# A change to a kernel

A Trainium2 kernel in Tile. Each change is traced through the code before it is run; then its result is given, and at the end why.

## The inputs

From the reference program:

~~~python
kernel_name = 'mk_seq_preln_d1_jaxref_r4_3aadac'
_drawn_inputs = setup_inputs
def setup_inputs(seed: int=0):
    np.random.seed(seed)
    _w = jnp.asarray
    def _L0_attn_setup():
        import jax, jax.numpy as jnp
        import numpy as np
        B, S, D = (4, 256, 512)
        H, G = (16, 2)
        HD = D // H
        def rotate_half(x):
            x1, x2 = (x[..., :x.shape[-1] // 2], x[..., x.shape[-1] // 2:])
            return jnp.concatenate([-x2, x1], axis=-1)
        key = jax.random.key(seed)
        ks = jax.random.split(key, 9)
        scale = 0.02
        return {'x': jax.random.normal(ks[0], (B, S, D), jnp.float32), 'wq': jax.random.normal(ks[1], (D, D), jnp.float32) * scale, 'bq': jnp.zeros((D,), jnp.float32), 'wk': jax.random.normal(ks[2], (D, G * HD), jnp.float32) * scale, 'bk': jnp.zeros((G * HD,), jnp.float32), 'wv': jax.random.normal(ks[3], (D, G * HD), jnp.float32) * scale, 'bv': jnp.zeros((G * HD,), jnp.float32), 'wo': jax.random.normal(ks[4], (D, D), jnp.float32) * scale, 'bo': jnp.zeros((D,), jnp.float32)}
    _L0_attn_in = _L0_attn_setup()
    def _L0_ffn_setup():
        import jax, jax.numpy as jnp
        import numpy as np
        E4M3_MAX = 448.0
        def _quant_e4m3(t):
            amax = jnp.max(jnp.abs(t)).astype(jnp.float32)
            scale = jnp.maximum(amax / E4M3_MAX, 1e-12)
            fp8 = (t.astype(jnp.float32) / scale).astype(jnp.float8_e4m3fn)
            return (fp8, scale)
        def _scaled_mm(a_fp8, b_fp8, sa, sb):
            acc = jnp.matmul(a_fp8.astype(jnp.float32), b_fp8.astype(jnp.float32))
            return (acc * (sa * sb)).astype(jnp.bfloat16)
        key = jax.random.key(seed)
        k1, k2 = jax.random.split(key)
        x = jax.random.normal(k1, (4, 512, 512), dtype=jnp.bfloat16)
        weight = (jax.random.normal(k2, (512, 512), dtype=jnp.bfloat16) * 0.02).astype(jnp.bfloat16)
        return {'x': x, 'weight': weight}
    _L0_ffn_in = _L0_ffn_setup()
    _d = {'L0_attn_x': _L0_attn_in['x'], 'L0_attn_wq': _L0_attn_in['wq'], 'L0_attn_bq': _L0_attn_in['bq'], 'L0_attn_wk': _L0_attn_in['wk'], 'L0_attn_bk': _L0_attn_in['bk'], 'L0_attn_wv': _L0_attn_in['wv'], 'L0_attn_bv': _L0_attn_in['bv'], 'L0_attn_wo': _L0_attn_in['wo'], 'L0_attn_bo': _L0_attn_in['bo'], 'L0_ffn_weight': _L0_ffn_in['weight']}
    _x0 = _d['L0_attn_x']
    _d['L0_attn_x'] = jax.random.normal(jax.random.fold_in(jax.random.key(seed), 1), (2, 2048, 512), dtype=_x0.dtype)
    del _x0
    return _d
def setup_inputs(seed=0):
    import zlib
    import numpy as np
    out = dict(_drawn_inputs(seed))
    spreads = {'L0_attn_bq': (0.0, 0.8),
     'L0_attn_bk': (0.0, 0.8),
     'L0_attn_bv': (0.0, 0.1),
     'L0_attn_bo': (0.0, 0.1)}
    factors = {'L0_attn_wq': 8.0, 'L0_attn_wk': 8.0, 'L0_attn_wv': 8.0}
    for name, (base, spread) in spreads.items():
        noise = np.random.default_rng([zlib.crc32(name.encode()), seed]).standard_normal(out[name].shape)
        drawn = base * np.exp(spread * noise) if base else spread * noise
        out[name] = jnp.asarray(drawn.astype(out[name].dtype))
    for name, factor in factors.items():
        out[name] = (out[name] * factor).astype(out[name].dtype)
    return out
~~~

## The kernel

This version passes the check below.

~~~python
from contextlib import ExitStack
import concourse.bass as bass
import concourse.tile as tile
from concourse import bass_isa, mybir
from concourse._compat import with_exitstack
from concourse.masks import make_identity
F32 = mybir.dt.float32
F32R = mybir.dt.float32r
BF16 = mybir.dt.bfloat16
U32 = mybir.dt.uint32
AF = mybir.ActivationFunctionType
ALU = mybir.AluOpType
AX = mybir.AxisListType
P = 128
HEADS = 16
GROUPS = 2
HD = 32
TB = 512
NT = TB // P
EPS = 1e-5
E4M3_MAX = 448.0
@with_exitstack
def preln_attn_fp8_ffn_kernel(
    ctx: ExitStack,
    tc: tile.TileContext,
    x: bass.AP,
    wq: bass.AP,
    bq: bass.AP,
    wk: bass.AP,
    bk: bass.AP,
    wv: bass.AP,
    bv: bass.AP,
    wo: bass.AP,
    bo: bass.AP,
    w_ffn: bass.AP,
    cos_t: bass.AP,
    sin_t: bass.AP,
    rot_t: bass.AP,
    out: bass.AP,
):
    nc = tc.nc
    B, S, D = x.shape
    NB = S // TB
    NTS = S // P
    NKB = S // TB
    DC = D // P
    NBLK = B * NB
    QUADS = HEADS // 4
    KD = GROUPS * HD
    SCALE = 1.0 / HD
    HB = 256
    HT = HB // P
    HALVES = TB // HB
    ROUND = 4
    ROUNDS = NTS // ROUND
    LEAD = 4
    ON_PE, ON_DVE, OTHER = "PE", "DVE", "other"
    LATER = "later"
    BACK = HB
    const = ctx.enter_context(tc.tile_pool(name="const", bufs=1))
    xpool = ctx.enter_context(tc.tile_pool(name="x", bufs=3))
    keys = ctx.enter_context(tc.tile_pool(name="keys", bufs=1))
    wide = ctx.enter_context(tc.tile_pool(name="wide", bufs=1))
    ppool = ctx.enter_context(tc.tile_pool(name="p", bufs=4))
    papool = ctx.enter_context(tc.tile_pool(name="pa", bufs=5))
    w2 = ctx.enter_context(tc.tile_pool(name="w2", bufs=6))
    cs = ctx.enter_context(tc.tile_pool(name="cs", bufs=1))
    small = ctx.enter_context(tc.tile_pool(name="small", bufs=4))
    dram = ctx.enter_context(tc.tile_pool(name="dram", bufs=1, space=bass.MemoryType.DRAM))
    ps_t = ctx.enter_context(tc.tile_pool(name="ps_t", bufs=1, space=bass.MemoryType.PSUM))
    ps_s = ctx.enter_context(tc.tile_pool(name="ps_s", bufs=1, space=bass.MemoryType.PSUM))
    ps_av = ctx.enter_context(tc.tile_pool(name="ps_av", bufs=1, space=bass.MemoryType.PSUM))
    def t2(name, dtype=F32):
        return w2.tile([P, TB], dtype, tag="w2", name=name)
    spread = [0]
    S_BANKS = 3
    s_next = [0]
    lent = [S_BANKS - 1]
    def s_bank():
        if s_next[0] == lent[0]:
            s_next[0] = (s_next[0] + 1) % S_BANKS
        tag = f"s{s_next[0]}"
        s_next[0] = (s_next[0] + 1) % S_BANKS
        return tag
    def bank(name, dtype=F32):
        shape = [P, TB * 4 // mybir.dt.size(dtype)] if dtype != F32 else [P, TB]
        if attending[0]:
            if lent[0] is None:
                lent[0] = s_next[0]
            return ps_s.tile(shape, dtype, tag=f"s{lent[0]}", name=name)
        if name[:2] in ("pk", "pq"):
            pool, tag = (ps_av, "av") if name[1] == "k" else (ps_s, f"s{S_BANKS - 1}")
            return pool.tile(shape, dtype, tag=tag, name=name)
        spread[0] += 1
        return ps_t.tile(shape, dtype, tag="EO"[spread[0] % 2], name=name)
    def give_back():
        if attending[0]:
            lent[0] = None
    x_in = x.rearrange("b (n t p) d -> (b n) p t d", t=NT, p=P)
    y_out = out.rearrange("b (n t p) d -> (b n) p t d", t=NT, p=P)
    def load_x(n, name):
        t = xpool.tile([P, NT, D], F32, tag="x", name=f"x_{name}_{n}")
        nc.sync.dma_start(t, x_in[n])
        return t
    x_kv = {0: load_x(0, "kv")}
    wkv_sb = const.tile([P, DC, 2 * KD], F32, tag="wkv", name="wkv_sb")
    nc.scalar.dma_start(wkv_sb[:, :, :KD], wk.rearrange("(c p) n -> p c n", p=P))
    nc.scalar.dma_start(wkv_sb[:, :, KD:], wv.rearrange("(c p) n -> p c n", p=P))
    bkv_sb = const.tile([2 * KD, 1], F32, tag="bkv", name="bkv_sb")
    bq_sb = const.tile([P, DC], F32, tag="bq", name="bq_sb")
    with nc.allow_non_contiguous_dma(reason="biases onto partitions"):
        nc.scalar.dma_start(bkv_sb[:KD], bk.rearrange("(p o) -> p o", o=1))
        nc.scalar.dma_start(bkv_sb[KD:], bv.rearrange("(p o) -> p o", o=1))
    rot_sb = const.tile([P, P], F32, tag="rot", name="rot_sb")
    nc.scalar.dma_start(rot_sb, rot_t)
    attending = [False]
    def load_tables(n):
        blk = n % NB
        if attending[0]:
            csb = cs.tile([P, 2, TB], F32, tag="cs", name=f"cs_{n}")
        else:
            csb = papool.tile([P, 2, TB], F32, tag="pa", name=f"cs_{n}")
        nc.sync.dma_start(csb[:, 0, :], cos_t[:, blk * TB : (blk + 1) * TB])
        nc.sync.dma_start(csb[:, 1, :], sin_t[:, blk * TB : (blk + 1) * TB])
        return csb
    tables = {0: load_tables(0)}
    x_kv[1] = load_x(1, "kv")
    wq_sb = const.tile([P, DC, D], F32, tag="wq", name="wq_sb")
    nc.scalar.dma_start(wq_sb, wq.rearrange("(c p) n -> p c n", p=P))
    with nc.allow_non_contiguous_dma(reason="biases onto partitions"):
        nc.scalar.dma_start(bq_sb, bq.rearrange("(c p) -> p c", p=P))
    tables[1] = load_tables(1)
    x_kv[2] = load_x(2, "kv")
    wo_sb = const.tile([P, DC, D], F32, tag="wo", name="wo_sb")
    bo_sb = const.tile([P, D], F32, tag="bo", name="bo_sb")
    ident = const.tile([P, P], F32, tag="ident", name="ident")
    make_identity(nc, ident)
    ident_bf = const.tile([P, P], BF16, tag="ident_bf", name="ident_bf")
    nc.vector.tensor_copy(ident_bf, ident)
    neg_half = const.tile([P, NT], F32, tag="neg_half", name="neg_half")
    nc.gpsimd.memset(neg_half, -0.5)
    ones = const.tile([P, HD], F32, tag="ones", name="ones")
    nc.gpsimd.memset(ones, 1.0)
    sel = const.tile([P, 4, P], F32R, tag="sel", name="sel")
    nc.gpsimd.memset(sel.bitcast(F32), 0.0)
    for j in range(4):
        nc.gpsimd.memset(sel[j * HD : j * HD + 2, j, :].bitcast(F32), -1.0)
    mrow = const.tile([P, HB], F32R, tag="mrow", name="mrow")
    nc.gpsimd.memset(mrow.bitcast(F32), 0.0)
    def layernorm_stats(src, mean, rstd, name, tiles=range(NT)):
        stats = small.tile([P, NT, 6], F32, tag="stats", name=f"stats_{name}")
        mv = small.tile([P, NT, 2], F32, tag="mv", name=f"mv_{name}")
        for i in tiles:
            yield ON_DVE
            nc.vector.bn_stats(stats[:, i, :], src[:, i, :])
            nc.vector.bn_aggr(mv[:, i, :], stats[:, i, :])
        at = slice(tiles[0], tiles[-1] + 1)
        var = small.tile([P, NT], F32, tag="var", name=f"var_{name}")
        nc.vector.tensor_scalar(var[:, at], mv[:, at, 1], EPS, None, ALU.add)
        nc.vector.tensor_copy(mean[:, at], mv[:, at, 0])
        nc.gpsimd.tensor_tensor(rstd[:, at], var[:, at], neg_half[:, at], ALU.pow)
        if attending[0]:
            yield LATER
    def quantized_scale(amax, scale, inv, name):
        across = bank(f"across_{name}")
        nc.tensor.transpose(across[:1, :P], amax, ident)
        whole = small.tile([1, 1], F32, tag="whole", name=f"whole_{name}")
        nc.vector.tensor_reduce(whole, across[:1, :P], AX.X, ALU.max)
        give_back()
        down = bank(f"down_{name}")
        nc.tensor.matmul(down[:, :1], sel[:1, 0, :].bitcast(F32), whole, start=True, stop=True)
        nc.vector.tensor_scalar(scale, down[:, :1], -1.0 / E4M3_MAX, 1e-12, ALU.mult, ALU.max)
        give_back()
        nc.vector.reciprocal(inv, scale)
    def round_e4m3(dst, v, magic):
        nc.vector.tensor_scalar(
            magic.bitcast(U32), v.bitcast(U32), 0x7F800000, None, ALU.bitwise_and
        )
        nc.vector.tensor_scalar(magic, magic, 2.0**-6, 1.5 * 2.0**20, ALU.max, ALU.mult)
        yield ON_DVE
        nc.vector.tensor_tensor(v, v, magic, ALU.add)
        nc.vector.tensor_tensor(dst, v, magic, ALU.subtract)
    def halves(src, rows, name):
        hi = t2(f"hi_{name}", F32R)
        lo = t2(f"lo_{name}", F32R)
        nc.scalar.copy(hi[:rows], src)
        nc.gpsimd.tensor_tensor(lo[:rows], src, hi[:rows].bitcast(F32), ALU.subtract)
        return hi, lo
    mean1 = const.tile([P, NBLK, NT], F32, tag="mean1", name="mean1")
    rstd1 = const.tile([P, NBLK, NT], F32, tag="rstd1", name="rstd1")
    def normalized(n, xt, xnT, name):
        def normalize(i):
            if attending[0]:
                xn = t2(f"xn_{name}_{i}")
            else:
                xn = ppool.tile([P, 2, TB], F32, tag="p", name=f"xn_{name}_{i}")[:, 0, :]
            nc.vector.tensor_scalar(
                xn,
                xt[:, i, :],
                mean1[:, n, i : i + 1],
                rstd1[:, n, i : i + 1],
                ALU.subtract,
                ALU.mult,
            )
            return xn
        for i in range(0, NT, 2):
            xn = {}
            for h in (i, i + 1):
                yield ON_DVE
                xn[h] = normalize(h)
            for h in (i, i + 1):
                yield ON_PE
                tp = bank(f"tp_{name}_{h}")
                for c in range(DC):
                    nc.tensor.transpose(
                        tp[:, c * P : (c + 1) * P], xn[h][:, c * P : (c + 1) * P], ident
                    )
                nc.scalar.copy(
                    xnT[:, :, h * P : (h + 1) * P], tp.rearrange("p (c t) -> p c t", c=DC)
                )
                give_back()
    def product(dst, lhs, rhs, chunks=DC):
        for c in range(chunks):
            yield ON_PE
            nc.tensor.matmul(dst, lhs(c), rhs(c), start=(c == 0), stop=(c == chunks - 1))
    sign = const.tile([P, 1], F32, tag="sign", name="sign")
    nc.vector.tensor_reduce(sign, rot_sb, AX.X, ALU.add)
    nc.vector.tensor_scalar(sign, sign, -1.0, None, ALU.mult)
    def swapped(q, rows, name):
        t = t2(f"sw_{name}")
        half = HD // 2
        for at in range(0, rows, half):
            to = at ^ half
            nc.sync.dma_start(t[to : to + half, :], q[at : at + half, :])
        return t
    def rotate(t, csb, rows):
        nc.vector.scalar_tensor_tensor(
            t[:rows], t[:rows], sign[:rows], csb[:rows, 1, :], ALU.mult, ALU.mult
        )
    def rotated(q, csb, name):
        yield ON_PE
        r = bank(f"r_{name}")
        nc.tensor.matmul(r, rot_sb, q, start=True, stop=True)
        yield ON_DVE
        u = t2(f"u_{name}")
        nc.vector.tensor_tensor(u, r, csb[:, 1, :], ALU.mult)
        return u
    def rope(dst, q, u, rows, csb):
        nc.gpsimd.tensor_tensor(q[:rows], q[:rows], csb[:rows, 0, :], ALU.mult)
        nc.gpsimd.tensor_tensor(dst, u[:rows], q[:rows], ALU.add)
    stacked = {
        what: keys.tile([P, GROUPS, S], F32R, tag=what, name=what) for what in ("kS", "dkS")
    }
    halves_far = {
        (what, b): dram.tile([KD, 2, S], F32, tag=f"{what}_far_{b}", name=f"{what}_far_{b}")
        for what in ("kS", "dkS")
        for b in range(B)
    }
    vX = {}
    kx = const.tile([KD, BACK + TB], F32, tag="kx", name="kx")
    def stack(dst, src):
        for r, part in enumerate(src):
            nc.sync.dma_start(dst(slice(r * HD, (r + 1) * HD)).bitcast(F32), part)
    def fetch_keys(what, b, g):
        far = halves_far[what, b]
        stack(
            lambda rows: stacked[what][rows, g, :],
            [far[g * HD : (g + 1) * HD, h, :] for h in (0, 0, 1, 1)],
        )
    xnT_far = {
        n: dram.tile([P, DC, TB], F32, tag=f"xnT_far_{n}", name=f"xnT_far_{n}")
        for n in range(1, NBLK)
    }
    def load_xnT(n):
        t = xpool.tile([P, DC, TB], F32, tag="x", name=f"xnT_q_{n}")
        nc.sync.dma_start(t, xnT_far[n])
        return t
    def project_kv(n, xt, xnT, csb):
        b, blk = divmod(n, NB)
        yield from layernorm_stats(xt, mean1[:, n, :], rstd1[:, n, :], f"1_{n}")
        yield from normalized(n, xt, xnT, f"kv_{n}")
        if n > 0:
            nc.sync.dma_start(xnT_far[n], xnT)
        if b not in vX:
            vX[b] = wide.tile([P, NTS, GROUPS, HD], F32, tag="vX", name=f"vX_{b}", bufs=2)
        pk = bank(f"pk_{n}")
        yield from product(pk, lambda c: wkv_sb[:, c, :], lambda c: xnT[:, c, :])
        if blk == 0:
            nc.gpsimd.memset(kx[:, :BACK], 0.0)
        else:
            nc.gpsimd.tensor_copy(kx[:, :BACK], kx[:, TB:])
        kv = t2(f"kv_{n}")
        nc.scalar.activation(kv, pk, AF.Identity, bias=bkv_sb)
        give_back()
        if attending[0]:
            u = swapped(kv, KD, f"k_{n}")
        else:
            u = yield from rotated(kv, csb, f"k_{n}")
        yield ON_PE
        tv = bank(f"tv_{n}")
        for i in range(NT):
            nc.tensor.transpose(tv[:, i * P : (i + 1) * P], kv[:, i * P : (i + 1) * P], ident)
        nc.scalar.copy(
            vX[b][:, blk * NT : (blk + 1) * NT, :, :].rearrange("p i g d -> p i (g d)"),
            tv.rearrange("p (i k) -> p i k", i=NT)[:, :, KD:],
        )
        give_back()
        if attending[0]:
            beside.insert(0, Job(stack_keys(n, kv, u, csb), due=step[0] + 2))
        else:
            yield from stack_keys(n, kv, u, csb)
    def stack_keys(n, kv, u, csb):
        b, blk = divmod(n, NB)
        if attending[0]:
            yield ON_DVE
            rotate(u, csb, KD)
        rope(kx[:, BACK:], kv, u, KD, csb)
        cols = slice(blk * TB, (blk + 1) * TB)
        for what in ("kS", "dkS"):
            yield OTHER
            if what == "kS":
                src = kx[:, BACK:]
            else:
                src = t2(f"dk_{n}")[:KD]
                nc.gpsimd.tensor_tensor(src, kx[:, BACK:], kx[:, :TB], ALU.subtract)
            if attending[0]:
                yield LATER
                yield OTHER
            far = halves_far[what, b]
            for h, part in enumerate(halves(src, KD, f"{what}_{n}")):
                nc.sync.dma_start(far[:, h, cols], part[:KD].bitcast(F32))
            if b == 0:
                far = far.rearrange("(g d) h t -> d h g t", g=GROUPS)
                stack(
                    lambda rows: stacked[what][rows, :, cols],
                    [far[:, h, :, cols] for h in (0, 0, 1, 1)],
                )
        keys_done.add(n)
    keys_done = set()
    q_raw = {}
    def project_q(n, xnT, csb):
        q = wide.tile([P, QUADS, TB], F32, tag="q", name=f"q_{n}", bufs=2)
        for m in range(QUADS):
            pq = bank(f"pq_{n}_{m}")
            yield from product(
                pq, lambda c, m=m: wq_sb[:, c, m * P : (m + 1) * P], lambda c: xnT[:, c, :]
            )
            raw = q[:, m, :]
            nc.scalar.activation(raw, pq, AF.Identity, bias=bq_sb[:, m : m + 1])
            give_back()
            if attending[0]:
                u = swapped(raw, P, f"q_{n}_{m}")
                beside.insert(0, Job(turn(n, m, raw, u, csb), due=step[0] + 2))
            else:
                u = yield from rotated(raw, csb, f"q_{n}_{m}")
                rope(raw, raw, u, P, csb)
                q_raw[n, m] = raw
    def turn(n, m, raw, u, csb):
        yield ON_DVE
        rotate(u, csb, P)
        rope(raw, raw, u, P, csb)
        q_raw[n, m] = raw
    quads = [(n, quad) for n in range(NBLK) for quad in range(QUADS)]
    units = [(k, half) for k in range(len(quads)) for half in range(HALVES)]
    qst = {}
    def stack_queries(k):
        n, quad = quads[k]
        hi, lo = halves(q_raw.pop((n, quad)), P, f"q_{n}_{quad}")
        qst[k] = wide.tile([P, 4, TB], F32R, tag="qst", name=f"qst_{k}", bufs=2)
        far = dram.tile([P, 2, TB], F32, tag=f"q_far_{k % 2}", name=f"q_far_{k}")
        for h, part in enumerate((hi, lo)):
            nc.sync.dma_start(far[:, h, :], part.bitcast(F32))
        far = far.rearrange("(j d) h t -> d h j t", j=4)
        stack(lambda rows: qst[k][rows, :, :], [far[:, h, :, :] for h in (0, 1, 0, 1)])
    def batch(k):
        return quads[k][0] // NB
    def group(k):
        return quads[k][1] // (QUADS // GROUPS)
    split = []
    def split_maxima():
        if split:
            mview, mx = split.pop()
            nc.vector.tensor_tensor(
                mview[:, :, :, 1], mx, mview[:, :, :, 0].bitcast(F32), ALU.subtract
            )
    def scores_for_maxima():
        for u, (k, half) in enumerate(units):
            part = small.tile([P, HT, 4, NKB], F32, tag="part", name=f"part_{u}", bufs=3)
            order = [(i, kb) for i in range(HT) for kb in range(NKB)]
            for i, kb in order if u else sorted(order, key=lambda at: at[1]):
                for j in range(4):
                    s = ps_s.tile([P, TB], F32, tag=s_bank(), name=f"s_{u}_{i}_{kb}_{j}")
                    at = (half * HT + i) * P
                    nc.tensor.matmul(
                        s,
                        qst[k][:, j, at : at + P],
                        stacked["kS"][:, group(k), kb * TB : (kb + 1) * TB],
                        start=True,
                        stop=True,
                    )
                    nc.vector.tensor_reduce(part[:, i, j, kb : kb + 1], s, AX.X, ALU.max)
                    if j == 1:
                        split_maxima()
                        yield u
                if (i, kb) == (HT - 1, NKB - 1):
                    mview = mrow.rearrange("p (i j r) -> p i j r", i=HT, j=4)
                    mx = small.tile([P, HT, 4], F32, tag="mx", name=f"mx_{u}")
                    nc.vector.tensor_reduce(mx, part, AX.X, ALU.max)
                    nc.scalar.copy(mview[:, :, :, 0], mx)
                    split.append((mview, mx))
                yield u
    maxima = {}
    def gather_maxima(u):
        split_maxima()
        tp = ps_s.tile([P, TB], F32, tag=s_bank(), name=f"mtp_{u}")
        for i in range(HT):
            nc.tensor.transpose(
                tp[:, i * P : (i + 1) * P], mrow[:, i * P : (i + 1) * P].bitcast(F32), ident
            )
        mT = wide.tile([P, HB], F32R, tag="mT", name=f"mT_{u}")
        nc.scalar.copy(mT, tp[:, :HB])
        maxima[u] = mT
    mean2 = const.tile([P, NBLK, NT], F32, tag="mean2", name="mean2")
    rstd2 = const.tile([P, NBLK, NT], F32, tag="rstd2", name="rstd2")
    amax2 = const.tile([P, NBLK * NT], F32, tag="amax2", name="amax2")
    y_far = [
        dram.tile([P, NT, D], F32, tag=f"y_far_{n}", name=f"y_far_{n}") for n in range(NBLK - 2)
    ]
    y_near = {}
    def add_bias(xt, i):
        nc.gpsimd.tensor_tensor(xt[:, i, :], xt[:, i, :], bo_sb, ALU.add)
    def add_output(n, xt, attn, i, dims=range(DC)):
        po = bank(f"po_{n}_{i}_{dims[0]}")
        yield from product(
            po,
            lambda c: attn[:, dims[c], i * P : (i + 1) * P],
            lambda c: wo_sb[:, dims[c], :],
            len(dims),
        )
        yield ON_DVE
        nc.vector.tensor_tensor(xt[:, i, :], po, xt[:, i, :], ALU.add)
        give_back()
    def second_norm(n, xt, tiles=range(NT)):
        yield from layernorm_stats(
            xt, mean2[:, n, :], rstd2[:, n, :], f"2_{n}_{tiles[0]}", tiles
        )
        ends = small.tile([P, NT, 2], F32, tag="ends", name=f"ends_{n}_{tiles[0]}")
        for i in tiles:
            for e, op in enumerate((ALU.max, ALU.min)):
                yield ON_DVE
                nc.vector.tensor_reduce(ends[:, i, e : e + 1], xt[:, i, :], AX.X, op)
        at = slice(tiles[0], tiles[-1] + 1)
        yield ON_DVE
        for e in range(2):
            end = ends[:, at, e]
            nc.vector.tensor_tensor(end, end, mean2[:, n, at], ALU.subtract)
            nc.vector.tensor_tensor(end, end, rstd2[:, n, at], ALU.mult)
        nc.vector.tensor_reduce(
            amax2[:, n * NT + tiles[0] : n * NT + tiles[-1] + 1],
            ends[:, at, :],
            AX.X,
            ALU.max,
            apply_absolute_value=True,
        )
    def finish_block(n, attn):
        yield OTHER
        xt = x_res.pop(n)
        for i in range(NT):
            add_bias(xt, i)
            yield from add_output(n, xt, attn, i)
        if n < len(y_far):
            nc.sync.dma_start(y_far[n], xt)
        else:
            y_near[n] = xt
        beside.append(Job(ending(second_norm(n, xt), f"res_{n}")))
        if n == NBLK - 2:
            fetch_y(0, xpool, "x")
            fetch_y(1, wide, "xnT")
            fetch_y(2, wide, "q", bufs=2)
            fetch_y(3, wide, "attn", bufs=2)
    def finish_most(n, xt, attn):
        for i in range(NT):
            add_bias(xt, i)
            yield from add_output(n, xt, attn, i, range(DC - 1))
    def finish_rest(n, xt, attn, half):
        tiles = range(half * HT, (half + 1) * HT)
        for i in tiles:
            yield from add_output(n, xt, attn, i, range(DC - 1, DC))
        beside.append(Job(second_norm(n, xt, tiles)))
        y_near[n] = xt
    def fetch_y(n, pool, tag, **more):
        y_near[n] = pool.tile([P, NT, D], F32, tag=tag, name=f"y_{n}", **more)
        nc.sync.dma_start(y_near[n], y_far[n])
    w_scale = const.tile([P, 1], F32, tag="w_scale", name="w_scale")
    wT = const.tile([P, DC, D], BF16, tag="wT", name="wT")
    def prepare_weight(w_all):
        w = [w_all[:, o, :] for o in range(DC)]
        wmax = small.tile([P, DC], F32, tag="wmax", name="wmax")
        for o in range(DC):
            yield ON_DVE
            nc.vector.tensor_reduce(
                wmax[:, o : o + 1], w[o], AX.X, ALU.max, apply_absolute_value=True
            )
        wmax1 = small.tile([P, 1], F32, tag="wmax1", name="wmax1")
        nc.vector.tensor_reduce(wmax1, wmax, AX.X, ALU.max)
        yield LATER
        yield ON_PE
        inv = const.tile([P, 1], F32, tag="winv", name="winv")
        quantized_scale(wmax1, w_scale, inv, "w")
        for o in range(DC):
            yield ON_DVE
            v = t2(f"w_scaled_{o}")
            nc.vector.tensor_scalar(v, w[o], inv, None, ALU.mult)
            magic = t2(f"w_magic_{o}")
            yield from round_e4m3(w[o], v, magic)
            yield ON_PE
            tp = bank(f"wtp_{o}", BF16)[:, :D].rearrange("p (c t) -> p c t", c=DC)
            for c in range(DC):
                nc.tensor.transpose(tp[:, c, :], w[o][:, c * P : (c + 1) * P], ident_bf)
            nc.scalar.copy(wT[:, :, o * P : (o + 1) * P], tp)
            give_back()
    def run(steps):
        for _ in steps:
            pass
    def wide_block(tag, name, bufs=1):
        return wide.tile([P, DC, TB], F32, tag=tag, name=name, bufs=bufs)
    def together(*runs):
        live = list(runs)
        while live:
            for steps, n in list(live):
                for _ in range(n):
                    if next(steps, "end") == "end":
                        live.remove((steps, n))
                        break
    def first(steps, n):
        for _ in range(n):
            if next(steps, "end") == "end":
                return
            yield
    FRONT = 1 + 3 * NT
    MIDDLE = DC + 1
    QUERIES = DC + 2
    scores = scores_for_maxima()
    PART = HT * 2
    with tc.manual_schedule():
        xnT = {
            0: wide_block("xnT", "xnT_kv_0"),
            1: wide_block("attn", "xnT_kv_1", 2),
            2: wide_block("attn", "xnT_kv_2", 2),
        }
        kv = {n: project_kv(n, x_kv[n], xnT[n], tables[n]) for n in (0, 1)}
        q0 = project_q(0, xnT[0], tables[0])
        run(first(kv[0], FRONT))
        together((kv[0], 1), (first(kv[1], FRONT), 2))
        x_kv[3] = load_x(3, "kv")
        kv[2] = project_kv(2, x_kv[2], xnT[2], load_tables(2))
        queries = first(q0, 1 + QUERIES)
        together((kv[1], 1), (queries, 1), (first(kv[2], FRONT), 2))
        assert (0, 0) in q_raw
        stack_queries(0)
        nc.sync.dma_start(wo_sb, wo.rearrange("(c p) n -> p c n", p=P))
        nc.sync.dma_start(bo_sb, bo.partition_broadcast(P))
        queries = first(q0, QUERIES)
        together((kv[2], 1), (queries, 1))
        kv[3] = project_kv(3, x_kv[3], wide_block("q", "xnT_kv_3", 2), load_tables(3))
        together((first(kv[3], FRONT), 2), (first(scores, PART), 1))
        together((first(kv[3], MIDDLE), 1), (first(scores, PART), 1))
        together((kv[3], 1), (first(scores, PART), 1))
        run(first(scores, PART))
        gather_maxima(0)
    attending[0] = True
    class Job:
        def __init__(self, steps, kind=None, due=0):
            self.steps = steps
            self.due = due
            self.kind = kind
            if kind is None:
                self.step()
        def step(self):
            self.kind = next(self.steps, None)
            if self.kind == LATER:
                self.due = step[0] + 1
                self.kind = next(self.steps)
    step = [0]
    queue = [Job(q0, ON_PE)]
    beside = []
    finishing = []
    attn_of = {}
    def fill(kind, pieces=1):
        for _ in range(pieces):
            able = [
                (jobs, job)
                for jobs, some in ((finishing, 1), (queue, 1), (beside, len(beside)))
                for job in jobs[:some]
                if job.kind in (kind, OTHER) and job.due <= step[0]
            ]
            if able:
                jobs, job = able[0]
                job.step()
                if job.kind is None:
                    jobs.remove(job)
    x_res = {}
    x_taken, x_done, x_asked = [], set(), set()
    def advance():
        for jobs in (queue, beside):
            if jobs:
                jobs[0].step()
                if jobs[0].kind is None:
                    jobs.pop(0)
    def take_x(name):
        while len(x_taken) >= 3 and x_taken[-3] not in x_done:
            advance()
        x_taken.append(name)
    def ending(steps, name):
        yield from steps
        x_done.add(name)
    def later(project, n, x, *makes):
        yield OTHER
        made = [make() for make in makes]
        csb = load_tables(n)
        yield from project(n, x, *made, csb)
    def enqueue(u):
        k, half = units[u]
        n, quad = quads[k]
        if half == 0 and quad == 0:
            if NB + n < NBLK:
                m = NB + n
                take_x(f"kv_{m}")
                make = lambda m=m: wide_block("xnT", f"xnT_kv_{m}")
                steps = later(project_kv, m, load_x(m, "kv"), make)
                queue.append(Job(ending(steps, f"kv_{m}")))
            if n + 1 < NBLK:
                take_x(f"q_{n + 1}")
                steps = later(project_q, n + 1, load_xnT(n + 1))
                queue.append(Job(ending(steps, f"q_{n + 1}")))
            if n == NBLK - 2:
                take_x("w")
                w_all = xpool.tile([P, DC, D], BF16, tag="x", name="w_ffn")
                nc.sync.dma_start(w_all, w_ffn.rearrange("(c p) k -> p c k", p=P))
                queue.append(Job(ending(prepare_weight(w_all), "w")))
        soon = len(queue) <= 2 and u % (QUADS * HALVES) > 0 or n == NBLK - 1
        free = len(x_taken) < 3 or x_taken[-3] in x_done
        if n > 0 and n - 1 not in x_asked and soon and (free or len(queue) <= 1):
            x_asked.add(n - 1)
            take_x(f"res_{n - 1}")
            x_res[n - 1] = load_x(n - 1, "res")
            if n == NBLK - 1:
                take_x(f"res_{n}")
                x_res[n] = load_x(n, "res")
        if n == NBLK - 1 and quad == 3 and half == 0:
            for m, what in ((4, "kS"), (5, "dkS")):
                y_near[m] = stacked[what][:, 0, :].bitcast(F32).rearrange(
                    "p (i d) -> p i d", i=NT
                )
                nc.sync.dma_start(y_near[m], y_far[m])
        if half == 0:
            if k + 1 < len(quads) and k + 1 not in qst:
                while quads[k + 1] not in q_raw:
                    advance()
                stack_queries(k + 1)
            b = batch(k)
            if b + 1 < B and n == (b + 1) * NB - 1:
                if quad == 2:
                    while (b + 2) * NB - 1 not in keys_done:
                        advance()
                    fetch_keys("kS", b + 1, 0)
                    fetch_keys("dkS", b + 1, 0)
            if b > 0 and n == b * NB and quad == 0:
                fetch_keys("kS", b, 1)
                fetch_keys("dkS", b, 1)
    def finish_heads(u, avs):
        k, half = units[u]
        n, quad = quads[k]
        both = w2.tile([P, 2, HB], F32, tag="w2", name=f"both_{u}")
        nc.scalar.copy(both, avs)
        for c in range(HB // P):
            yield ON_DVE
            piece = both[:, 1, c * P : (c + 1) * P]
            nc.vector.reciprocal(piece, piece)
        nc.gpsimd.tensor_tensor(
            attn_of[n][:, quad, half * HB : (half + 1) * HB], both[:, 0, :], both[:, 1, :], ALU.mult
        )
        if n == NBLK - 1:
            if quad == QUADS - 2 and half == HALVES - 1:
                queue.append(Job(finish_most(n, x_res[n], attn_of[n])))
            elif quad == QUADS - 1:
                queue.append(Job(finish_rest(n, x_res[n], attn_of[n], half)))
        elif quad == QUADS - 1 and half == HALVES - 1:
            queue.append(Job(finish_block(n, attn_of.pop(n))))
    def columns(u, chunks, probs, sums, avs):
        k, half = units[u]
        for kc, p in zip(chunks, probs):
            for j in range(4):
                nc.tensor.matmul(
                    avs[j * HD : (j + 1) * HD, 0, :],
                    vX[batch(k)][:, kc, group(k), :],
                    p[:, j, :],
                    start=(kc == 0),
                    stop=(kc == NTS - 1),
                    tile_position=(0, j * HD),
                    skip_group_check=True,
                )
        for i, pa in enumerate(sums):
            for j in range(4):
                nc.tensor.matmul(
                    avs[j * HD : (j + 1) * HD, 1, :],
                    ones,
                    pa[:, j, :],
                    start=False,
                    stop=(chunks[-1] == NTS - 1 and i == len(sums) - 1),
                    tile_position=(0, j * HD),
                    skip_group_check=True,
                )
    def add_pair(u, kc, a, b):
        pa = papool.tile([P, 4, HB], F32, tag="pa", name=f"pa_{u}_{kc}")
        nc.gpsimd.tensor_tensor(pa, a, b, ALU.add)
        return pa
    def probabilities(u, T, kc):
        k, half = units[u]
        if kc < 2:
            for j in range(4):
                nc.tensor.matmul(
                    T[:, j, :],
                    sel[:, j, :],
                    maxima[u],
                    start=(j % 2 == 0),
                    stop=True,
                    skip_group_check=True,
                )
        for j in range(0, 4, 2):
            nc.tensor.matmul(
                T[:, j : j + 2, :],
                stacked["dkS"][:, group(k), kc * P : (kc + 1) * P],
                qst[k][:, j : j + 2, half * HB : (half + 1) * HB],
                start=False,
                stop=True,
                skip_group_check=True,
            )
        p = ppool.tile([P, 4, HB], F32, tag="p", name=f"p_{u}_{kc}")
        nc.scalar.activation(p, T, AF.Exp, scale=SCALE)
        return p
    with tc.manual_schedule():
        for _ in range(LEAD):
            next(scores)
        for u, (k, half) in enumerate(units):
            n, quad = quads[k]
            if half == 0 and quad == 0:
                attn_of[n] = wide.tile(
                    [P, QUADS, TB], F32, tag="attn", name=f"attn_{n}", bufs=2
                )
            enqueue(u)
            banks = [
                ps_t.tile([P, 4, HB], F32, tag="EO"[parity], name=f"T_{u}_{parity}")
                for parity in range(2)
            ]
            far_sums = []
            ending_soon = u >= len(units) - 2
            pieces = 2 if ending_soon else 1
            for r in range(ROUNDS):
                chunks = list(range(r * ROUND, (r + 1) * ROUND))
                step[0] += 1
                last = r == ROUNDS - 1
                next(scores, None)
                probs = [probabilities(u, banks[kc % 2], kc) for kc in chunks[:2]]
                pair = add_pair(u, chunks[0], *probs)
                next(scores, None)
                if last and u + 1 < len(units):
                    gather_maxima(u + 1)
                if r > 0:
                    fill(ON_PE, pieces)
                probs.append(probabilities(u, banks[0], chunks[2]))
                next(scores, None)
                probs.append(probabilities(u, banks[1], chunks[3]))
                if ending_soon:
                    fill(ON_DVE)
                if last:
                    sums = [pair, *probs[2:], *far_sums[1:]]
                else:
                    sums = []
                    far_sums.append(add_pair(u, chunks[2], *probs[2:]))
                    nc.gpsimd.dma_start(out=far_sums[r], in_=pair, accum_op=ALU.add)
                if r == 2:
                    nc.gpsimd.dma_start(out=far_sums[1], in_=far_sums[0], accum_op=ALU.add)
                fill(ON_PE, pieces)
                next(scores, None)
                fill(ON_DVE, 2)
                if r == 0:
                    avs = ps_av.tile([P, 2, HB], F32, tag="av", name=f"avs_{u}")
                columns(u, chunks, probs, sums, avs)
            finishing.append(Job(finish_heads(u, avs)))
        attending[0] = False
        for jobs in (finishing, queue, beside):
            while jobs:
                jobs[0].step()
                if jobs[0].kind is None:
                    jobs.pop(0)
    xmax = small.tile([P, 1], F32, tag="xmax", name="xmax")
    nc.vector.tensor_reduce(xmax, amax2, AX.X, ALU.max)
    x_scale = small.tile([P, 1], F32, tag="x_scale", name="x_scale")
    x_inv = small.tile([P, 1], F32, tag="x_inv", name="x_inv")
    quantized_scale(xmax, x_scale, x_inv, "x")
    times = const.tile([P, NBLK, NT], F32, tag="times", name="times")
    nc.vector.tensor_scalar(times, rstd2, x_inv, None, ALU.mult)
    plus = const.tile([P, NBLK, NT], F32, tag="plus", name="plus")
    nc.vector.scalar_tensor_tensor(plus, mean2, -1.0, times, ALU.mult, ALU.mult)
    y_scale = small.tile([P, 1], F32, tag="y_scale", name="y_scale")
    nc.vector.tensor_tensor(y_scale, x_scale, w_scale, ALU.mult)
    rounded = {}
    def round_half(n, half):
        v = ppool.tile([P, 2, D], F32, tag="p", name=f"v8_{n}_{half}")
        magic = wide.tile([P, 2, D], F32, tag="qst", name=f"magic_{n}_{half}", bufs=2)
        xq = papool.tile([P, 2, D], BF16, tag="pa", name=f"xq_{n}_{half}")
        for h in range(2):
            i = 2 * half + h
            nc.scalar.activation(
                v[:, h, :],
                y_near[n][:, i, :],
                AF.Identity,
                bias=plus[:, n, i : i + 1],
                scale=times[:, n, i : i + 1],
            )
        run(round_e4m3(xq, v, magic))
        rounded[n, half] = v, xq
    def transposed(n, i):
        xq = rounded[n, i // 2][1]
        tp = ps_s.tile([P, DC, P], BF16, tag=f"s{i % 2}", name=f"xtp_{n}_{i}")
        for c in range(DC):
            nc.tensor.transpose(tp[:, c, :], xq[:, i % 2, c * P : (c + 1) * P], ident_bf)
        xqT = w2.tile([P, DC, P], BF16, tag="w2", name=f"xqT_{n}_{i}")
        nc.scalar.copy(xqT, tp)
        return xqT
    def multiplied(n, i, xqT):
        v = rounded[n, i // 2][0]
        py = ps_t.tile([P, D], F32, tag="EO"[i % 2], name=f"py_{n}_{i}")
        for c in range(DC):
            nc.tensor.matmul(py, xqT[:, c, :], wT[:, c, :], start=(c == 0), stop=(c == DC - 1))
        y = w2.tile([P, D], BF16, tag="w2", name=f"y_{n}_{i}")
        nc.scalar.activation(y, py, AF.Copy, scale=y_scale)
        nc.vector.tensor_tensor(v[:, i % 2, :], y_near[n][:, i, :], y, ALU.add)
        if i % 2:
            nc.sync.dma_start(y_out[n][:, i - 1 : i + 1, :], v)
    with tc.manual_schedule():
        tiles = [(n, i) for n in range(NBLK) for i in range(NT)]
        AHEAD = 4
        for n, i in tiles[:AHEAD:2]:
            round_half(n, i // 2)
        ready = transposed(0, 0)
        for at, (n, i) in enumerate(tiles):
            if i % 2 == 0 and at + AHEAD < len(tiles):
                m, j = tiles[at + AHEAD]
                round_half(m, j // 2)
            ahead = transposed(*tiles[at + 1]) if at + 1 < len(tiles) else None
            multiplied(n, i, ready)
            ready = ahead
_INS = [
    "L0_attn_x",
    "L0_attn_wq",
    "L0_attn_bq",
    "L0_attn_wk",
    "L0_attn_bk",
    "L0_attn_wv",
    "L0_attn_bv",
    "L0_attn_wo",
    "L0_attn_bo",
    "L0_ffn_weight",
]
_OUTS = [((2, 2048, 512), "float32")]
def _tables(seq):
    import numpy as np
    exponent = np.arange(0, HD, 2, dtype=np.float32) / np.float32(HD)
    inv_freq = np.float32(1.0) / np.power(np.float64(2500), exponent).astype(np.float32)
    freqs = np.outer(inv_freq, np.arange(seq, dtype=np.float32)).astype(np.float32)
    freqs = np.tile(freqs, (P // (HD // 2), 1))
    rot = np.zeros((P, P), np.float32)
    for m in range(P):
        lower = m % HD < HD // 2
        rot[m + HD // 2 if lower else m - HD // 2, m] = -1.0 if lower else 1.0
    return {"cos": np.cos(freqs), "sin": np.sin(freqs), "rot": rot}
def kernel(**inputs):
    import numpy as _np
    import concourse.bacc as _bacc
    import concourse.tile as _tile
    from concourse import mybir as _mybir
    from concourse.bass_utils import run_bass_kernel_spmd as _run
    nc = _bacc.Bacc("TRN2", target_bir_lowering=False, num_devices=1)
    arrays, args = {}, []
    given = {name: inputs[name] for name in _INS}
    given.update(_tables(inputs["L0_attn_x"].shape[1]))
    for name, a in given.items():
        a = _np.ascontiguousarray(a)
        arrays[f"in_{name}_dram"] = a
        args.append(nc.dram_tensor(f"in_{name}_dram", a.shape, _mybir.dt.from_np(a.dtype), kind="ExternalInput").ap())
    for i, (shape, dtype) in enumerate(_OUTS):
        dt = _mybir.dt.from_np(_np.dtype(dtype))
        args.append(nc.dram_tensor(f"out_{i}_dram", shape, dt, kind="ExternalOutput").ap())
    with _tile.TileContext(nc) as tc:
        preln_attn_fp8_ffn_kernel(tc, *args)
    r = _run(nc, [arrays], core_ids=[0])
    return r.results[0]["out_0_dram"]
~~~

## The check

Each version is built for the chip and then run in the instruction-level simulator with its race detector on. The run must end, and the outputs must be finite and agree with the reference within bounds. A version can fail by a data race, a semaphore race, a deadlock, NaN or inf, wrong values, a read of memory that it has not written, or a refusal by the build. The simulator fills memory that was never written with NaN and refuses most reads of bytes that still belong to an earlier tile. Tile gives a tile its slot at its first write; tiles of one tag take their slots in the order in which the code first writes them, while other ready work may be reordered; a deadlock over slots is found when the kernel is built.

## Change 1, to the kernel above

~~~diff
--- before.py
+++ after.py
@@ -62,7 +62,7 @@
     keys = ctx.enter_context(tc.tile_pool(name="keys", bufs=1))
     wide = ctx.enter_context(tc.tile_pool(name="wide", bufs=1))
     ppool = ctx.enter_context(tc.tile_pool(name="p", bufs=4))
-    papool = ctx.enter_context(tc.tile_pool(name="pa", bufs=5))
+    papool = ctx.enter_context(tc.tile_pool(name="pa", bufs=3))
     w2 = ctx.enter_context(tc.tile_pool(name="w2", bufs=6))
     cs = ctx.enter_context(tc.tile_pool(name="cs", bufs=1))
     small = ctx.enter_context(tc.tile_pool(name="small", bufs=4))
@@ -132,7 +132,6 @@
     tables[1] = load_tables(1)
     x_kv[2] = load_x(2, "kv")
     wo_sb = const.tile([P, DC, D], F32, tag="wo", name="wo_sb")
-    bo_sb = const.tile([P, D], F32, tag="bo", name="bo_sb")
     ident = const.tile([P, P], F32, tag="ident", name="ident")
     make_identity(nc, ident)
     ident_bf = const.tile([P, P], BF16, tag="ident_bf", name="ident_bf")
@@ -427,8 +426,9 @@
         dram.tile([P, NT, D], F32, tag=f"y_far_{n}", name=f"y_far_{n}") for n in range(NBLK - 2)
     ]
     y_near = {}
-    def add_bias(xt, i):
-        nc.gpsimd.tensor_tensor(xt[:, i, :], xt[:, i, :], bo_sb, ALU.add)
+    def add_bias(xt):
+        rows = bo.partition_broadcast(P).unsqueeze(1).broadcast_to([P, NT, D])
+        nc.gpsimd.dma_start(out=xt, in_=rows, accum_op=ALU.add)
     def add_output(n, xt, attn, i, dims=range(DC)):
         po = bank(f"po_{n}_{i}_{dims[0]}")
         yield from product(
@@ -465,8 +465,9 @@
     def finish_block(n, attn):
         yield OTHER
         xt = x_res.pop(n)
+        add_bias(xt)
+        yield LATER
         for i in range(NT):
-            add_bias(xt, i)
             yield from add_output(n, xt, attn, i)
         if n < len(y_far):
             nc.sync.dma_start(y_far[n], xt)
@@ -479,8 +480,9 @@
             fetch_y(2, wide, "q", bufs=2)
             fetch_y(3, wide, "attn", bufs=2)
     def finish_most(n, xt, attn):
+        add_bias(xt)
+        yield LATER
         for i in range(NT):
-            add_bias(xt, i)
             yield from add_output(n, xt, attn, i, range(DC - 1))
     def finish_rest(n, xt, attn, half):
         tiles = range(half * HT, (half + 1) * HT)
@@ -559,7 +561,6 @@
         assert (0, 0) in q_raw
         stack_queries(0)
         nc.sync.dma_start(wo_sb, wo.rearrange("(c p) n -> p c n", p=P))
-        nc.sync.dma_start(bo_sb, bo.partition_broadcast(P))
         queries = first(q0, QUERIES)
         together((kv[2], 1), (queries, 1))
         kv[3] = project_kv(3, x_kv[3], wide_block("q", "xnT_kv_3", 2), load_tables(3))
@@ -582,6 +583,7 @@
                 self.due = step[0] + 1
                 self.kind = next(self.steps)
     step = [0]
+    NEVER = 10**9
     queue = [Job(q0, ON_PE)]
     beside = []
     finishing = []
@@ -591,7 +593,7 @@
             able = [
                 (jobs, job)
                 for jobs, some in ((finishing, 1), (queue, 1), (beside, len(beside)))
-                for job in jobs[:some]
+                for job in [job for job in jobs if job.due < NEVER][:some]
                 if job.kind in (kind, OTHER) and job.due <= step[0]
             ]
             if able:
@@ -599,14 +601,15 @@
                 job.step()
                 if job.kind is None:
                     jobs.remove(job)
+    without_x = {}
     x_res = {}
     x_taken, x_done, x_asked = [], set(), set()
     def advance():
         for jobs in (queue, beside):
-            if jobs:
-                jobs[0].step()
-                if jobs[0].kind is None:
-                    jobs.pop(0)
+            for job in [job for job in jobs if job.due < NEVER][:1]:
+                job.step()
+                if job.kind is None:
+                    jobs.remove(job)
     def take_x(name):
         while len(x_taken) >= 3 and x_taken[-3] not in x_done:
             advance()
@@ -644,6 +647,8 @@
             x_asked.add(n - 1)
             take_x(f"res_{n - 1}")
             x_res[n - 1] = load_x(n - 1, "res")
+            if n - 1 in without_x:
+                without_x.pop(n - 1).due = 0
             if n == NBLK - 1:
                 take_x(f"res_{n}")
                 x_res[n] = load_x(n, "res")
@@ -668,11 +673,10 @@
             if b > 0 and n == b * NB and quad == 0:
                 fetch_keys("kS", b, 1)
                 fetch_keys("dkS", b, 1)
-    def finish_heads(u, avs):
+    def finish_heads(u, both, sums):
         k, half = units[u]
         n, quad = quads[k]
-        both = w2.tile([P, 2, HB], F32, tag="w2", name=f"both_{u}")
-        nc.scalar.copy(both, avs)
+        nc.scalar.copy(both[:, 1, :], sums)
         for c in range(HB // P):
             yield ON_DVE
             piece = both[:, 1, c * P : (c + 1) * P]
@@ -686,13 +690,17 @@
             elif quad == QUADS - 1:
                 queue.append(Job(finish_rest(n, x_res[n], attn_of[n], half)))
         elif quad == QUADS - 1 and half == HALVES - 1:
-            queue.append(Job(finish_block(n, attn_of.pop(n))))
-    def columns(u, chunks, probs, sums, avs):
+            job = Job(finish_block(n, attn_of.pop(n)))
+            if n not in x_res:
+                job.due = NEVER
+                without_x[n] = job
+            queue.append(job)
+    def columns(u, chunks, probs, av):
         k, half = units[u]
         for kc, p in zip(chunks, probs):
             for j in range(4):
                 nc.tensor.matmul(
-                    avs[j * HD : (j + 1) * HD, 0, :],
+                    av[j * HD : (j + 1) * HD, :],
                     vX[batch(k)][:, kc, group(k), :],
                     p[:, j, :],
                     start=(kc == 0),
@@ -700,19 +708,27 @@
                     tile_position=(0, j * HD),
                     skip_group_check=True,
                 )
-        for i, pa in enumerate(sums):
+    def sum_up(dst, parts, start, stop):
+        for i, part in enumerate(parts):
             for j in range(4):
                 nc.tensor.matmul(
-                    avs[j * HD : (j + 1) * HD, 1, :],
+                    dst[j * HD : (j + 1) * HD, :],
                     ones,
-                    pa[:, j, :],
-                    start=False,
-                    stop=(chunks[-1] == NTS - 1 and i == len(sums) - 1),
+                    part[:, j, :],
+                    start=start and i == 0,
+                    stop=stop and i == len(parts) - 1,
                     tile_position=(0, j * HD),
                     skip_group_check=True,
                 )
     def add_pair(u, kc, a, b):
-        pa = papool.tile([P, 4, HB], F32, tag="pa", name=f"pa_{u}_{kc}")
+        far = kc % ROUND == 2
+        pa = papool.tile(
+            [P, 4, HB],
+            F32,
+            tag="pa" if far else "pair",
+            name=f"pa_{u}_{kc}",
+            bufs=3 if far else 2,
+        )
         nc.gpsimd.tensor_tensor(pa, a, b, ALU.add)
         return pa
     def probabilities(u, T, kc):
@@ -754,6 +770,7 @@
                 for parity in range(2)
             ]
             far_sums = []
+            whole = u == len(units) - 1
             ending_soon = u >= len(units) - 2
             pieces = 2 if ending_soon else 1
             for r in range(ROUNDS):
@@ -773,10 +790,7 @@
                 probs.append(probabilities(u, banks[1], chunks[3]))
                 if ending_soon:
                     fill(ON_DVE)
-                if last:
-                    sums = [pair, *probs[2:], *far_sums[1:]]
-                else:
-                    sums = []
+                if not (last and whole):
                     far_sums.append(add_pair(u, chunks[2], *probs[2:]))
                     nc.gpsimd.dma_start(out=far_sums[r], in_=pair, accum_op=ALU.add)
                 if r == 2:
@@ -786,8 +800,18 @@
                 fill(ON_DVE, 2)
                 if r == 0:
                     avs = ps_av.tile([P, 2, HB], F32, tag="av", name=f"avs_{u}")
-                columns(u, chunks, probs, sums, avs)
-            finishing.append(Job(finish_heads(u, avs)))
+                columns(u, chunks, probs, avs[:, 0, :])
+                if u > 0 and r == 0:
+                    sum_up(avs[:, 1, :], far_before[1:3], False, False)
+                elif u > 0 and r == 1:
+                    sum_up(avs[:, 1, :], far_before[3:], False, True)
+                    finishing.append(Job(finish_heads(u - 1, both, avs[:, 1, :])))
+            both = w2.tile([P, 2, HB], F32, tag="both", name=f"both_{u}", bufs=1)
+            nc.scalar.copy(both[:, 0, :], avs[:, 0, :])
+            far_before = far_sums
+        sums = ps_s.tile([P, TB], F32, tag=s_bank(), name="sums_last")[:, :HB]
+        sum_up(sums, [pair, *probs[2:], *far_sums[1:]], True, True)
+        finishing.append(Job(finish_heads(u, both, sums)))
         attending[0] = False
         for jobs in (finishing, queue, beside):
             while jobs:
~~~

### Trace

1. Hunks in order.
 - `papool` drops from 5 to 3 slots.
 - `bo_sb` and its load go. `add_bias` becomes one accumulating DMA over `xt` [128, 4, 512], with `yield LATER` after it in `finish_block` and `finish_most`.
 - `NEVER` and `without_x` park a `finish_block` job whose x is not loaded; `fill` and `advance` skip parked jobs.
 - `finish_heads(u, both, sums)` takes a new tile `both` (tag "both", 1 slot).
 - `columns` writes only row 0 of `avs`; `sum_up` writes row 1 for the previous unit, in rounds 0 and 1.
 - `add_pair` uses tag "pair" (2 slots) for pairs and "pa" (3 slots) for far sums.
 - Every unit but the last now makes four far sums. The last unit sums into a `ps_s` bank.

2. Space. Before: 5 × 4096 B in `papool` and 2048 B for `bo_sb`. After: 3 × 4096 + 2 × 4096 in `papool` and 2048 B for `both`. The total per partition is unchanged.

3. `add_bias`. Is the operand legal? The DMA is issued by GpSimd, fp32 to fp32; the Trainium skill's DMA page ties accumulation to SWDGE and allows a source to repeat. The destination names each element once. Tile sees the load of `xt`, the accumulate and the later VectorE add on one tile, so they are ordered. How `unsqueeze` and `broadcast_to` build the AP is not printed.

4. PSUM flags. `columns` at kc=0 runs with `start=True` for all four j, one quadrant each, which clears that bank's bits in every quadrant. `sum_up(avs[:, 1, :], far_before[1:3], False, False)` follows in round 0, so its first write overwrites and later ones add; round 1 adds `far_before[3:]`. The skill's PSUM page states exactly this per-bank, per-quadrant rule. `sums_last` has its own bank and `start=True` on the first part of each quadrant. The values are right: far0 goes into far1 at r == 2, so [1:3] and [3:] cover all 16 chunks.

5. `both`, 1 slot. `both_u` is first written at the end of unit u. `finish_heads(u - 1, ...)` is made in round 1 of u; in round 2 `fill(ON_DVE, 2)` gives it two pieces, `finishing` being first, which runs both reciprocals and the GpSimd multiply. `both_{u-1}` is finished before `both_u` is written.

6. Parked jobs. `finish_block` first yields OTHER, so it has not touched `x_res` or a bank when `due = NEVER` is set. `without_x.pop(n - 1).due = 0` follows the load. `take_x` can still advance the other jobs. No fault appears here.

7. Tag "pa" before attention. `load_tables` runs with `attending[0]` false for n = 0, 1, 2, 3, each giving a "pa" tile. Three slots: cs_0, cs_1, cs_2. When cs_3 is loaded, kv[1] has been run to its end, so cs_1 is free. The slots then hold cs_0 and cs_3. kv[2] and kv[3] finish before attention, so two slots come free.

8. Is cs_0 free too? `q0 = project_q(0, xnT[0], tables[0])` keeps it. A quad costs 4 product yields and 2 in `rotated`, so `1 + QUERIES` = 7 and then 6 steps finish m = 0 and m = 1 and stop at the first yield of m = 2. The rest is `queue = [Job(q0, ON_PE)]`. For m = 2 and 3 the tables are read in `turn`, by `rotate(u, csb, P)` on VectorE and by `rope` on GpSimd.

9. When do those run? In unit 0 the PE pieces are 1, 2, 2, 2 over rounds 0 to 3. `enqueue(0)` does not advance: `x_taken` is short and (0, 1) is already in `q_raw`. Quad m = 2 takes 4 pieces and ends in round 2; m = 3 takes 4 more and ends in round 0 of unit 1. Its `turn` is due two steps later, in round 2 of unit 1. Until then cs_0 holds one "pa" slot, leaving two.

10. Far sums of unit 0.
 - Round 0: far0 (pa_0_2) takes the second slot.
 - Round 1: far1 (pa_0_6) takes the third.
 - Round 2: `far_sums.append(add_pair(u, chunks[2], *probs[2:]))` writes far2 (pa_0_10). far0 is still live, because its last reader, `dma_start(out=far_sums[1], in_=far_sums[0], ...)`, is written after this add. far1 is live until unit 1. cs_0 is live until unit 1, round 2. No slot is free.

11. Can something release one while the add waits? The add is on GpSimd. The releaser of far0 is a GpSimd DMA behind it, after the DMA of the pair into far2, which itself needs far2. The releaser of cs_0 is a GpSimd `rope` behind it as well. The release of far1 needs `far_sums[1]` to have received far0, again the DMA behind. On an in-order GpSimd queue every release stands behind the waiting add: a cycle. The kernel before had five slots for exactly cs_0, far0, far1, the pair and far2; the pairs left with two slots, and four tiles remain for three.

12. Does reordering rescue it? The far0 DMA is independent of far2 and could be moved ahead of the add if the scheduler reorders GpSimd's stream. The block stands under `tc.manual_schedule()`, whose name says that the order is the code's; its body is not printed. This is the remaining doubt.

13. Steady state. At round 0 of unit u+1, far1, far2 and far3 of unit u hold all three slots when far0' is added; their release is `sum_up` on PE, later in the code. PE gets there through `columns`, which needs no work from behind the waiting add, so this wait can resolve across engines. It is a weaker concern than step 10.

14. End phase: `xq` on "pa" with 3 slots. Two halves are rounded ahead, and the third at tile 0; the fourth, at tile 2, finds the first already transposed. This fits.

15. Weighing. Flags, sums, space, `both` and the parked jobs hold up. The fault met first is tag "pa" in unit 0, round 2: four live tiles, three slots, all releases behind the waiter. The build is expected to report a deadlock over slots, unless the GpSimd stream is reordered.

Verdict before the run: it deadlocks (chance of passing: 17 in 100).

### Result

The version deadlocked.

~~~text
DeadlockException: Deadlock detected!
Tile pa_0_10_911 (needed by I-912, InstTensorTensor from kernel.py::732) is waiting for a slot of tag 'pa' of pool 'pa' (bufs=3); all of that tag's slots are held by cs_0_104, pa_0_2_773, pa_0_6_837.
Tile p_0_14_973 (needed by I-974, InstActivation from kernel.py::756) is waiting for a slot of tag 'p' of pool 'p' (bufs=4); all of that tag's slots are held by p_0_10_899, p_0_11_909, p_0_12_951, p_0_13_955.
If the tiles on a line above must be live at the same time, raise bufs= for their tag or give some of them another tag.
  line 920, in kernel: with _tile.TileContext(nc) as tc:
~~~

## Trying a fix

Steps 8 to 11 found this: pa_0_10 waits on cs_0, pa_0_2 and pa_0_6; p_0_14 waits behind it, because p_0_10 and p_0_11 feed that add. The 5-to-3 cut set it off. cs_0 must leave tag "pa"; the "cs" slot is idle before attention.

~~~diff
--- before.py
+++ after.py
@@ -117,5 +117,5 @@
     def load_tables(n):
         blk = n % NB
-        if attending[0]:
+        if attending[0] or n == 0:
             csb = cs.tile([P, 2, TB], F32, tag="cs", name=f"cs_{n}")
         else:
~~~

The far sums then have all three "pa" slots once kv[1] to kv[3] end, and no space is added. The new risk is cs_4: its load on the sync queue waits for the turns of (0, 2) and (0, 3), written later, but their swapped loads stand before it. The wait of step 13, far0 of the next unit on sum_up, now shows; PE should reach it without GpSimd work from behind. Chance of passing: 76 in 100.

The patched version passed the check.

The run confirms that moving `cs_0` to pool `cs` clears the deadlock and that step 13's carried far sums resolve; it was not run on a chip. The patch cures the fault and keeps the whole change. It adds a wait: the load of `cs_4` now waits for the last turns that read `cs_0`. `bufs=4` on tag "pa" was another candidate, for 4096 B more per partition; it was not run, and no message shown tells whether that space is free.

## Why change 1 failed

The rule, from the message and the code, is that a tile's slot is freed only after its last access, so a tile's first write must not wait for a slot when the release of every holder stands behind that write, on its own queue or through another engine. Here the last read of far1, by `sum_up` on TensorE, waits for a GpSimd DMA behind the add. Before the change `bufs=5` held `cs_0`, two far sums, the pair and the new far sum together.

On a chip. The build stops while the instructions are being ordered, so no program exists and nothing reaches a chip.

The trace in hindsight. Steps 8 to 11 decided it.

Step 10 is false in a detail, "cs_0 is live until unit 1, round 2". The `turn` for m = 3 becomes due there, but `fill(ON_DVE, 2)` spends both pieces on `finish_heads(0, ...)`, as step 5 itself counted, so `cs_0` lives longer. The finding only gains by it.

Step 12 rested on the unprinted body of `tc.manual_schedule()`; the result settles that no reordering rescued the DMA.

To carry over. When a change lowers `bufs` and moves some users of a tag elsewhere, list every remaining user of that tag, setup tiles under other names included, and count live tiles at each first write against accesses written later. A full tag is a deadlock only if none of its slots can be released without the waiting write.
